# A change to a kernel

A Trainium2 kernel in Tile. Each change is traced through the code before it is run; then its result is given, and at the end why.

## The inputs

From the reference program:

~~~python
kernel_name = 'mk_xattn_ffn_d1_seqx_r4_3b9cda'
~~~

The reference program's inputs, by name, type and shape:

~~~text
x: float32 [8, 256, 512]
ctx_2048: float32 [8, 256, 512]
mask_Bx1x2048_fk1: float32 [8, 1, 512]
L0_xattn_Wq: float32 [256, 256]
L0_xattn_bq: float32 [256]
L0_xattn_Wk: float32 [256, 256]
L0_xattn_bk: float32 [256]
L0_xattn_Wv: float32 [256, 256]
L0_xattn_bv: float32 [256]
L0_ffn_router_w: float32 [8, 512]
L0_ffn_shared_gate: float32 [352, 512]
L0_ffn_shared_up: float32 [352, 512]
L0_ffn_shared_down: float32 [512, 352]
L0_ffn_w_gate: float32 [8, 352, 512]
L0_ffn_w_up: float32 [8, 352, 512]
L0_ffn_w_down: float32 [8, 512, 352]
~~~

## The kernel

This version passes the check below.

~~~python
from collections import deque
from contextlib import ExitStack
import concourse.bass as bass
import concourse.tile as tile
from concourse import mybir
from concourse.masks import make_identity, make_upper_triangular
from concourse._compat import with_exitstack
F32 = mybir.dt.float32
BF16 = mybir.dt.bfloat16
I32 = mybir.dt.int32
AF = mybir.ActivationFunctionType
ALU = mybir.AluOpType
AX = mybir.AxisListType
PSUM = bass.MemoryType.PSUM
P = 128
B, C, T = 8, 256, 512
HEADS, HD = 16, 16
E, I = 8, 352
NKC = T // P
ICH = [(0, 128), (128, 128), (256, 96)]
ECH = [(0, 128), (128, 128), (I - 128, 128)]
BIG = 1.0e6
EPS = 1e-5
NG = 4
NSTEP = 4
NB = B - 1
NS = 2 * B - 1
ROWS = NS * P
NOWHERE = 1 << 20
NT = 2 * NS + E - 1
@with_exitstack
def xattn_ffn_kernel(
    ctx: ExitStack,
    tc: tile.TileContext,
    x: bass.AP,
    src: bass.AP,
    mask: bass.AP,
    Wq: bass.AP,
    bq: bass.AP,
    Wk: bass.AP,
    bk: bass.AP,
    Wv: bass.AP,
    bv: bass.AP,
    router_w: bass.AP,
    shared_gate: bass.AP,
    shared_up: bass.AP,
    shared_down: bass.AP,
    w_gate: bass.AP,
    w_up: bass.AP,
    w_down: bass.AP,
    out: bass.AP,
):
    nc = tc.nc
    ctx.enter_context(tc.manual_schedule())
    def pool(name, bufs, **kw):
        return ctx.enter_context(tc.tile_pool(name=name, bufs=bufs, **kw))
    const = pool("const", 1)
    wts = pool("wts", 1)
    one = pool("one", 1)
    two = pool("two", 2)
    three = pool("three", 3)
    four = pool("four", 4)
    five = pool("five", 5)
    six = pool("six", 6)
    dram = pool("dram", 1, space=bass.MemoryType.DRAM)
    ps_s = pool("ps_s", 1, space=PSUM)
    ps_av = pool("ps_av", 1, space=PSUM)
    ps_m = pool("ps_m", 2, space=PSUM)
    ring = deque([1, 2, 0])
    def bank(shape, dt, name, own=False):
        ring.rotate(-1)
        i = 0 if own else ring[-1]
        if i == 0:
            return ps_m.tile(shape, dt, tag="long", name=name, bufs=1)
        if i in (3, 4):
            return ps_s.tile(shape, dt, tag=f"s{i - 2}", name=name)
        if i == 5:
            return ps_av.tile(shape, dt, tag="av", name=name)
        return ps_m.tile(shape, dt, tag="mm", name=name)
    turn = [0]
    def evacuate(dst, ps):
        turn[0] ^= 1
        if turn[0]:
            nc.vector.tensor_copy(dst, ps)
        else:
            nc.scalar.copy(dst, ps)
    S = {}
    def load_batch(b, queues=None):
        q1, q2 = queues or (nc.sync, nc.sync)
        xt = two.tile([P, 2, T], F32, tag="x", name=f"x{b}")
        q1.dma_start(out=xt, in_=x[b].rearrange("(h p) t -> p h t", p=P))
        mb = one.tile([P, T], F32, tag="mb", name=f"mb{b}")
        q2.dma_start(out=mb, in_=mask[b, 0].partition_broadcast(P))
        ct = one.tile([P, 2, T], F32, tag="ctx", name=f"ctx{b}")
        q1.dma_start(out=ct, in_=src[b].rearrange("(h p) t -> p h t", p=P))
        S[b] = {"x": xt, "mb": mb, "ctx": ct}
    def load_square(W, queue=nc.scalar):
        nat = five.tile([P, 2, C], F32, tag="acc", name="wnat")
        queue.dma_start(out=nat, in_=W.rearrange("(o p) c -> p o c", p=P))
        return nat
    S[0] = {
        "x": two.tile([P, 2, T], F32, tag="x", name="x0"),
        "mb": one.tile([P, T], F32, tag="mb", name="mb0"),
        "ctx": one.tile([P, 2, T], F32, tag="ctx", name="ctx0"),
    }
    mrow = three.tile([1, T], F32, tag="e", name="mrow")
    bflat = three.tile([2 * NG, 4, HD], F32, tag="e", name="bflat")
    rnat = three.tile([E, T], F32, tag="e", name="rnat")
    nc.sync.dma_start(out=mrow, in_=mask[0])
    wq_nat = load_square(Wq)
    for i in range(2):
        nc.sync.dma_start(out=S[0]["x"][:, i, :], in_=x[0, i * P : i * P + P, :])
    for side, bias in enumerate((bq, bk)):
        nc.scalar.dma_start(
            out=bflat[NG * side : NG * side + NG], in_=bias.rearrange("(c j d) -> c j d", j=4, d=HD)
        )
    wk_nat = load_square(Wk)
    for i in range(2):
        nc.sync.dma_start(out=S[0]["ctx"][:, i, :], in_=src[0, i * P : i * P + P, :])
    wv_nat = load_square(Wv, nc.sync)
    nc.sync.dma_start(out=rnat, in_=router_w)
    ident = const.tile([P, P], F32, name="ident")
    make_identity(nc, ident)
    rowis = const.tile([P, 32], F32, name="rowis")
    nc.vector.tensor_reduce(rowis, ident.rearrange("p (j r) -> p r j", j=4), AX.X, ALU.add)
    alpha = const.tile([P, 2, 2, NG // 2], F32, name="alpha")
    beta = const.tile([P, 2, 2], F32, name="beta")
    mine = const.tile([P, 2], F32, name="mine")
    mhalf = const.tile([P, 1], F32, name="mhalf")
    nc.gpsimd.memset(mhalf, -0.5)
    ones = const.tile([1, P], F32, name="ones")
    nc.gpsimd.memset(ones, 1.0)
    rank = const.tile([P, E], F32, name="rank")
    identb = const.tile([P, P], BF16, name="identb")
    before = const.tile([P, P], BF16, name="before")
    onesb = const.tile([P, P], BF16, name="onesb")
    base0 = const.tile([P, E], F32, name="base0")
    upto = const.tile([P, E, E], F32, name="upto")
    eights = const.tile([P, 8], F32, name="eights")
    thirds = const.tile([P, 3], F32, name="thirds")
    ncol = const.tile([P, 1], F32, name="ncol")
    tv = const.tile([P, NT], F32, name="tv")
    place0 = const.tile([P, 2, 2], F32, name="place0")
    HZ = []
    for i in range(2):
        HZ.append(const.tile([P, I], BF16, name=f"hz{i}"))
    bvb = const.tile([P, C], F32, name="bvb")
    NM = []
    for i in range(2):
        nm = const.tile([P, NSTEP, P], F32, name=f"nm{i}")
        NM.append(nm)
    xs = dram.tile([P * P, T], BF16, name="xs")
    whose = dram.tile([E * ROWS + P, 2], F32, name="whose")
    gu16 = dram.tile([E, 2, I, T], BF16, name="gu16")
    d16 = dram.tile([E, T, I], BF16, name="d16")
    zs = dram.tile([2 * ROWS, T], BF16, name="zs")
    ACC = [[dram.tile([P, T], F32, name=f"accd{b}_{tt}") for tt in range(2)] for b in range(NB - 1)]
    scattered = {}
    def scatter(to, rows, what, **bounds):
        i = nc.gpsimd.indirect_dma_start(
            to[:, :], bass.IndirectOffsetOnAxis(ap=rows, axis=0), what, None, **bounds
        ).ins
        before = scattered.setdefault(to.name, [])
        for j in before:
            tc.declare_no_dep(i, j, reason="no row is written twice")
        before.append(i)
    terms = const.tile([P, 2, 2, NG // 2], F32, name="terms")
    odd = const.tile([P, 2], F32, name="odd")
    def row_terms():
        nc.vector.tensor_reduce(odd, rowis.rearrange("p (r a) -> p a r", a=2), AX.X, ALU.add)
        nc.vector.memset(terms, 0.0)
        for a in range(2):
            r = HD * (1 - a)
            R0, R1, R2 = (rowis[:, r + i : r + i + 1] for i in range(3))
            nc.vector.tensor_reduce(mine[:, a : a + 1], rowis[:, HD * a : HD * a + HD], AX.X, ALU.add)
            nc.vector.tensor_scalar(beta[:, 0, a : a + 1], R0, -BIG, None, ALU.mult)
            nc.vector.tensor_add(beta[:, 1, a : a + 1], R0, R1)
            for R, big in ((R1, -BIG), (R0, BIG)):
                nc.vector.scalar_tensor_tensor(
                    terms[:, 0, a], R.to_broadcast([P, 2]), big, terms[:, 0, a], ALU.mult, ALU.add
                )
            nc.vector.tensor_sub(terms[:, 1, a], terms[:, 1, a], R1.to_broadcast([P, 2]))
            nc.vector.tensor_add(beta[:, 1, a : a + 1], beta[:, 1, a : a + 1], R2)
    bnat = const.tile([2 * NG, 4, 2, HD], F32, name="bnat")
    def bias_terms():
        for a in range(2):
            nc.scalar.mul(bnat[:, :, a, :], bflat, odd[: 2 * NG, a : a + 1])
        pt = ps_m.tile([P, 2, NG // 2, 2], F32, tag="long", name="pt", bufs=1)
        nc.tensor.transpose(
            pt.rearrange("p s c a -> p (s c a)"), bnat.rearrange("r j a d -> r (j a d)"), ident[: 2 * NG, : 2 * NG]
        )
        def spread_out():
            of = lambda side: pt[:, side].rearrange("p c a -> p a c")
            nc.vector.scalar_tensor_tensor(alpha[:, 0], of(0), 0.25, terms[:, 0], ALU.mult, ALU.add)
            nc.vector.tensor_add(alpha[:, 1], of(1), terms[:, 1])
        return spread_out
    WqT = wts.tile([P, 2, 2, 4, 2, HD], F32, name="WqT")
    WkT = wts.tile([P, 2, 2, 4, 2, HD], F32, name="WkT")
    WvT = wts.tile([P, 2, C], F32, name="WvT")
    def turn_square(nat, pool, tag):
        pt = pool.tile([P, 2, 2, P], F32, tag=tag, name="pt")
        for kc in range(2):
            for oh in range(2):
                nc.tensor.transpose(pt[:, kc, oh, :], nat[:, oh, kc * P : (kc + 1) * P], ident)
        return pt.rearrange("p k o c -> p k (o c)")
    guT = wts.tile([P, E, 2, NKC, I], BF16, name="guT")
    dT = wts.tile([P, E, 3, T], BF16, name="dT")
    sguT = wts.tile([P, 2, NKC, I + E], F32, name="sguT")
    sdT = wts.tile([P, 3, T], F32, name="sdT")
    def turn_router():
        nat = rnat
        pt = ps_m.tile([P, NKC, E], F32, tag="mm", name="pt")
        for kc in range(NKC):
            nc.tensor.transpose(pt[:, kc, :], nat[:, kc * P : (kc + 1) * P], ident[:E, :E])
        nc.scalar.copy(sguT[:, 1, :, I:], pt)
    def weight_thunks():
        def up_rows(W, dst, ic):
            i0, n = ICH[ic]
            nat = five.tile([P, T], F32, tag="acc", name="wnat")
            nc.sync.dma_start(out=nat[:n, :], in_=W[i0 : i0 + n, :])
            def go():
                pt = ps_m.tile([P, NKC, P], F32, tag="mm", name="pt")
                for kc in range(NKC):
                    nc.tensor.transpose(pt[:, kc, :n], nat[:n, kc * P : (kc + 1) * P], ident[:n, :n])
                nc.scalar.copy(dst[:, :, i0 : i0 + n], pt[:, :, :n])
            return go
        def down_rows(W, dst, hc):
            nat = five.tile([P, I], F32, tag="acc", name="wnat")
            nc.sync.dma_start(out=nat, in_=W[hc * P : (hc + 1) * P, :])
            def go():
                pt = ps_m.tile([P, 3, P], F32, tag="mm", name="pt")
                for ic, (i0, n) in enumerate(ICH):
                    nc.tensor.transpose(pt[:n, ic, :], nat[:, i0 : i0 + n], ident)
                cols = slice(hc * P, (hc + 1) * P)
                nc.scalar.copy(dst[:, 0:2, cols], pt[:, 0:2, :])
                nc.scalar.copy(dst[: ICH[2][1], 2, cols], pt[: ICH[2][1], 2, :])
            return go
        def of(gate, up, down, gu, d):
            for m, W in ((0, gate), (1, up)):
                for ic in range(3):
                    yield lambda W=W, m=m, ic=ic: up_rows(W, gu[:, m], ic)
            for hc in range(NKC):
                yield lambda hc=hc: down_rows(down, d, hc)
        todo = list(of(shared_gate, shared_up, shared_down, sguT, sdT))
        ahead = deque()
        def one_more():
            while todo and len(ahead) < 4:
                ahead.append(todo.pop(0)())
            ahead.popleft()()
        return [(0.5, one_more)] * len(todo)
    def expert_weights():
        flat = lambda t: t.rearrange("a c -> (a c)").rearrange("(n m) -> n m", n=16)
        def cast(e, i):
            W, to = ((w_gate, gu16[e, 0]), (w_up, gu16[e, 1]), (w_down, d16[e]))[i]
            nc.gpsimd.dma_start(out=flat(to), in_=flat(W[e]))
        def turned(e, i):
            if i < 2:
                nc.sync.dma_start_transpose(out=guT[:, e, i], in_=gu16[e, i])
            else:
                nc.sync.dma_start_transpose(out=dT[:, e, 0:2], in_=d16[e, :, : 2 * P])
                nc.sync.dma_start_transpose(out=dT[:, e, 2], in_=d16[e, :, I - P :])
                nc.gpsimd.memset(dT[: 3 * P - I, e, 2], 0.0)
        return [[lambda e=e, i=i, f=f: f(e, i) for e in range(E) for i in range(3)] for f in (cast, turned)]
    def norm_stats(row):
        mv = four.tile([P, 2], F32, tag="mv", name="mv")
        st = two.tile([P, 6], F32, tag="st", name="st")
        nc.vector.bn_stats(st, row)
        nc.vector.bn_aggr(mv, st)
        ve = two.tile([P, 1], F32, tag="ve", name="ve")
        nc.vector.tensor_scalar(ve, mv[:, 1:2], EPS, None, ALU.add)
        rs = four.tile([P, 1], F32, tag="rs", name="rs")
        nc.gpsimd.tensor_tensor(rs, ve, mhalf, ALU.pow)
        return mv, rs
    def mask_context(b, engine=nc.gpsimd):
        s = S[b]
        for i in range(2):
            engine.tensor_mul(s["ctx"][:, i, :], s["ctx"][:, i, :], s["mb"])
    def start_stats(b, i):
        s = S[b]
        s["stats", i] = norm_stats(s["x"][:, i, :])
    def start_norm(b, engine):
        s = S[b]
        s["xm"] = xm = one.tile([P, 2, T], F32, tag="xm", name=f"xm{b}")
        for i in range(2):
            mv, rs = s["stats", i]
            engine.tensor_scalar(xm[:, i, :], s["x"][:, i, :], mv[:, 0:1], rs, ALU.subtract, ALU.mult)
        for i in range(2):
            engine.tensor_mul(xm[:, i, :], xm[:, i, :], s["mb"])
    def project_v(b, only):
        if only == 0:
            V = two.tile([P, 4, HEADS // 2, 3, HD], F32, tag="V", name=f"V{b}")
            nc.gpsimd.memset(V[:, :, :, 1, :].rearrange("p s h d -> p (s h) d"), 1.0)
            S[b]["V"] = V
        V = S[b]["V"]
        ct = S[b]["ctx"]
        by_pair = lambda t: t.rearrange("p (h o d) -> p o h d", o=2, d=HD)
        for sc in (only,):
            ps = ps_m.tile([P, C], F32, tag="mm", name="psv")
            for kc in range(2):
                nc.tensor.matmul(
                    ps, ct[:, kc, sc * P : (sc + 1) * P], WvT[:, kc, :], start=(kc == 0), stop=(kc == 1)
                )
            for odd in range(2):
                nc.vector.scalar_tensor_tensor(
                    V[:, sc, :, 2 * odd, :],
                    by_pair(bvb)[:, odd], mcol[:, b * 4 + sc : b * 4 + sc + 1], by_pair(ps)[:, odd],
                    ALU.mult, ALU.add,
                )
    QK = {}
    EXTRA = {}
    def extra_rows(G, side, engine, which=(0, 1)):
        b, g = divmod(G, NG)
        if True:
            for a in which:
                t = three.tile([P, T], F32, tag="extra", name=f"extra{side}_{G + a}")
                at, be = alpha[:, side, a, g // 2 : g // 2 + 1], beta[:, side, a : a + 1]
                if engine is nc.scalar:
                    nc.scalar.activation(t, S[b]["mb"], AF.Identity, bias=be, scale=at)
                else:
                    engine.tensor_scalar(t, S[b]["mb"], at, be, ALU.mult, ALU.add)
                EXTRA[G + a, side] = t
    def project_qk(G, side, by_parts=False):
        b, g = divmod(G, NG)
        W, rhs = ((WqT, S[b]["xm"]), (WkT, S[b]["ctx"]))[side]
        ps = ps_m.tile([P, T], F32, tag="mm", name="psk" if side else "psq")
        def product(kc):
            nc.tensor.matmul(
                ps, W[:, kc, g // 2].rearrange("p j a d -> p (j a d)"), rhs[:, kc, :],
                start=(kc == 0), stop=(kc == 1),
            )
        def rows(a):
            t = four.tile([P, T], F32, tag="qk"[side], name=f"{'qk'[side]}{G + a}")
            nc.vector.scalar_tensor_tensor(
                t, ps, mine[:, a : a + 1], EXTRA.pop((G + a, side)), ALU.mult, ALU.add
            )
            QK.setdefault(G + a, []).append(t)
        if by_parts:
            return product, rows
        for i in range(2):
            product(i)
        for a in range(2):
            rows(a)
    def row_max(G, tci, half, tag="s1", later=False):
        q, k = QK[G]
        ps = ps_s.tile([P, 2, T], F32, tag=tag, name=tag)
        for jj in range(2):
            r = slice(32 * (2 * half + jj), 32 * (2 * half + jj) + 32)
            nc.tensor.matmul(ps[:, jj, :], q[r, tci * P : (tci + 1) * P], k[r, :], start=True, stop=True)
        c0 = 64 * half + HD * (1 - G % 2) + 2
        best = lambda: nc.vector.reduce_max(NM[G % 2][:, tci, c0 : c0 + 33 : 32], ps, axis=AX.X)
        if later:
            return best
        best()
    def take_max(G):
        q, _ = QK[G]
        ps = ps_m.tile([P, T], F32, tag="mm", name="psn")
        for tci in range(NSTEP):
            nc.tensor.transpose(ps[:, tci * P : (tci + 1) * P], NM[G % 2][:, tci, :], ident)
        nc.vector.tensor_sub(q, q, ps)
    ET = {}
    def exp_scores(G, sc, half, tag="s2"):
        q, k = QK[G]
        if (G, sc) not in ET:
            ET[G, sc] = {}
        ps = ps_s.tile([P, 2, T], F32, tag=tag, name="s2")
        for jj in range(2):
            r = slice(32 * (2 * half + jj), 32 * (2 * half + jj) + 32)
            nc.tensor.matmul(ps[:, jj, :], k[r, sc * P : (sc + 1) * P], q[r, :], start=True, stop=True)
        e = three.tile([P, 2, T], F32, tag="e", name="e")
        nc.scalar.activation(e, ps, AF.Exp)
        ET[G, sc][half] = e
    AVT = {}
    def attend(G, sc):
        b, g = divmod(G, NG)
        V = S[b]["V"]
        if sc == 0:
            AVT[G] = ps_av.tile([P, T], F32, tag="av", name="av")
        et = ET.pop((G, sc))
        for j in (2, 3, 0, 1):
            nc.tensor.matmul(
                AVT[G][32 * j : 32 * j + 32, :],
                V[:, sc, 2 * g + j // 2, j % 2 : j % 2 + 2, :].rearrange("p o d -> p (o d)"),
                et[j // 2][:, j % 2, :],
                start=(sc == 0),
                stop=(sc == NSTEP - 1),
            )
    UT = {}
    def divide_copy(G):
        u = one.tile([P, T], F32, tag="u", name=f"u{G}")
        nc.scalar.copy(u, AVT.pop(G))
        UT[G] = u
    OT = {}
    def divide(G):
        b, g = divmod(G, NG)
        u = UT.pop(G)
        ps = ps_m.tile([P, NSTEP, P], F32, tag="mm", name="psd")
        for tci in range(NSTEP):
            nc.tensor.transpose(ps[:, tci, :], u[:, tci * P : (tci + 1) * P], ident)
        if g % 2 == 0:
            OT[b, g // 2] = one.tile([P, NSTEP, 2, 4, HD], F32, tag="O", name=f"O{G}")
        blocks = ps.rearrange("p c (h k d) -> p (c h) k d", k=4, d=HD)
        rd = two.tile([P, 2 * NSTEP, 2, 1], F32, tag="rd16", name="rd")
        nc.vector.reciprocal(rd[:, :, :, 0], blocks[:, :, 1:3, 0])
        m = mcol[:, 4 * b : 4 * b + 4].rearrange("p (c o) -> p c o", o=1)
        by_c = rd.rearrange("p (c h) o x -> p c (h o x)", h=2)
        nc.vector.tensor_mul(by_c, by_c, m.to_broadcast([P, NSTEP, 4]))
        for o in range(2):
            nc.vector.tensor_mul(
                OT[b, g // 2][:, :, g % 2, o::2, :],
                ps.rearrange("p c (h k d) -> p c h k d", k=4, d=HD)[:, :, :, 3 * o, :],
                rd.rearrange("p (c h) o x -> p c h o x", h=2)[:, :, :, o, :].to_broadcast([P, NSTEP, 2, HD]),
            )
    def residual(b, tt):
        s = S[b]
        ps = ps_m.tile([P, T], F32, tag="mm", name="psx")
        O = OT.pop((b, tt)).rearrange("p c g j d -> p c (g j d)")
        for tci in range(NSTEP):
            nc.tensor.transpose(ps[:, tci * P : (tci + 1) * P], O[:, tci, :], ident)
        acc = five.tile([P, T], F32, tag="acc", name=f"acc{b}_{tt}")
        nc.vector.tensor_add(acc, s["x"][:, tt, :], ps)
        s["acc", tt] = acc
    def token_stats(b, tt):
        S[b]["tstats", tt] = norm_stats(S[b]["acc", tt])
    def token_norm(b, tt, engine=nc.gpsimd):
        s = S[b]
        acc = s["acc", tt]
        mv, rs = s.pop(("tstats", tt))
        xn = one.tile([P, T], F32, tag="rd", name="xn")
        engine.tensor_scalar(xn, acc, mv[:, 0:1], rs, ALU.subtract, ALU.mult)
        engine.tensor_add(acc, acc, xn)
        s["xn", tt] = xn
    LATE = {}
    def late(tag, n=4):
        if tag not in LATE:
            LATE[tag] = one.tile([P, n, T], BF16, tag=tag, name="late_" + tag)
        return LATE[tag]
    def turn_tokens(b, tt):
        s = S[b]
        xn = s.pop(("xn", tt))
        if tt == 0:
            s["xT"] = two.tile([P, NKC, C], F32, tag="xT", name=f"xT{b}")
        ps = ps_m.tile([P, NKC, P], F32, tag="mm", name="pst")
        for kc in range(NKC):
            nc.tensor.transpose(ps[:, kc, :], xn[:, kc * P : (kc + 1) * P], ident)
        cols = slice(tt * P, (tt + 1) * P)
        nc.scalar.copy(s["xT"][:, :, cols], ps)
        if (b, tt) == (B - 1, 1):
            s["xTb"] = late("xm")[:, 0, :].rearrange("p (k n) -> p k n", n=P)
            nc.vector.tensor_copy(s["xTb"], ps)
        else:
            s["xnb", tt] = two.tile([P, T], BF16, tag="xnb", name="xnb")
            (nc.vector if b == B - 1 else nc.gpsimd).tensor_copy(s["xnb", tt], xn)
    def route(b, tts=(0, 1)):
        n = len(tts)
        sm = lambda nm, k=E: one.tile([P, n, k], F32, tag=f"r{n}_" + nm, name=nm)
        wide = lambda t: t.to_broadcast([P, n, E])
        rank2 = rank.rearrange("p (o e) -> p o e", o=1).to_broadcast([P, n, E])
        both = one.tile([P, 2, n, E], F32, tag=f"r{n}_hit", name="hit")
        t = {}
        def logits():
            ps = ps_m.tile([P, n, E], F32, tag="mm", name="psr")
            for i, tt in enumerate(tts):
                cols = slice(tt * P, (tt + 1) * P)
                if "logT" in S[b]:
                    nc.tensor.transpose(ps[:, i, :], S[b]["logT"][:, cols], ident[:E, :E])
                else:
                    for kc in range(NKC):
                        nc.tensor.matmul(
                            ps[:, i, :], S[b]["xT"][:, kc, cols], sguT[:, 1, kc, I:],
                            start=(kc == 0), stop=(kc == NKC - 1),
                        )
            t["w"] = sm("w")
            nc.vector.tensor_copy(t["w"], ps)
        def shift():
            w, m = t["w"], sm("m", 1)
            nc.vector.reduce_max(m[:, :, 0], w, axis=AX.X)
            nc.vector.tensor_sub(w, w, wide(m))
            nc.scalar.activation(w, w, AF.Exp)
        def weights():
            w, m = t["w"], sm("m", 1)
            nc.vector.reduce_sum(m[:, :, 0], w, axis=AX.X)
            nc.vector.reciprocal(m, m)
            nc.vector.tensor_mul(w, w, wide(m))
        def pick(i):
            left = t["w"] if i == 0 else t["left"]
            best = sm("best", 1)
            t[i] = hit = both[:, i]
            nc.vector.reduce_max(best[:, :, 0], left, axis=AX.X)
            nc.vector.tensor_tensor(hit, left, wide(best), ALU.is_equal)
            nc.vector.tensor_mul(hit, hit, rank2)
        def first(i):
            first, hit = sm("first", 1), t[i]
            nc.vector.reduce_max(first[:, :, 0], hit, axis=AX.X)
            nc.vector.tensor_tensor(hit, hit, wide(first), ALU.is_equal)
            if i == 0:
                t["left"] = sm("left")
                nc.vector.scalar_tensor_tensor(t["left"], hit, -2.0, t["w"], ALU.mult, ALU.add)
        def combine():
            nc.vector.tensor_add(t[0], t[0], t[1])
            comb16 = one.tile([P, n, E], BF16, tag=f"r{n}_comb16", name="comb16")
            nc.vector.tensor_mul(comb16, t["w"], t[0])
            S[b]["comb"] = comb = sm("comb")
            nc.vector.tensor_scalar(comb, comb16, 0.5, None, ALU.mult)
        def of_choice(x):
            return x.rearrange("p (o t) e -> p o t e", o=1).to_broadcast([P, 2, n, E])
        def share():
            w16 = one.tile([P, n, E], BF16, tag=f"r{n}_comb16", name="comb16")
            nc.vector.tensor_copy(w16, t["w"])
            part = one.tile([P, 2, n, E], F32, tag=f"r{n}_part", name="part")
            nc.vector.scalar_tensor_tensor(part, both, 0.5, of_choice(w16), ALU.mult, ALU.mult)
            t["who"] = who = two.tile([P, 2, n, 2], F32, tag=f"r{n}_who", name="who")
            nc.vector.reduce_sum(who[:, :, :, 1], part, axis=AX.X)
            nc.vector.tensor_scalar(
                who[:, :, :, 0], place0[:, :, tts[0] : tts[0] + n], float(b * C), None, ALU.add
            )
            t["h16"] = h16 = one.tile([P, n, E], BF16, tag=f"r{n}_h16", name="h16")
            nc.vector.tensor_add(h16, t[0], t[1])
        def count():
            h16 = t["h16"]
            ps = ps_m.tile([P, n + 1, E], F32, tag="mm", name="psc")
            for i in range(n + 1):
                for j in range(min(i + 1, n)):
                    nc.tensor.matmul(
                        ps[:, i], before if i == j else onesb, h16[:, j], start=(j == 0), stop=(j == min(i, n - 1))
                    )
            start = NEXT[0]
            t["row"] = row = sm("row")
            nc.vector.tensor_tensor(
                row, ps[:, :n], start.rearrange("p (o e) -> p o e", o=1).to_broadcast([P, n, E]), ALU.add
            )
            NEXT[0] = two.tile([P, E], F32, tag="r_next", name="next")
            nc.vector.tensor_add(NEXT[0], start, ps[:, n])
        def place():
            part = one.tile([P, 2, n, E], F32, tag=f"r{n}_part", name="part")
            nc.vector.tensor_mul(part, both, of_choice(t["row"]))
            pos = one.tile([P, 2, n], F32, tag=f"r{n}_pos", name="pos")
            nc.vector.reduce_sum(pos, part, axis=AX.X)
            at = two.tile([P, 2, n], I32, tag=f"r{n}_at", name="at")
            nc.vector.tensor_copy(at, pos)
            for i, tt in enumerate(tts):
                for c in range(2):
                    scatter(xs, at[:, c, i : i + 1], S[b]["xnb", tt][:, :])
                    scatter(whose, at[:, c, i : i + 1], t["who"][:, c, i])
        ends = [combine] if (b, tts) == (B - 1, (1,)) else [share, count, place]
        return [
            (0.0, go) for go in (
                logits, shift, weights, lambda: pick(0), lambda: first(0), lambda: pick(1), lambda: first(1), *ends
            )
        ]
    PACKED = (NT + 7) // 8
    THIRDS = (NT + 2) // 3
    NEXT = [base0]
    M = {}
    def expert_map():
        sm = lambda nm, n: one.tile([P] + n, F32, tag="m_" + nm, name=nm)
        t = {}
        row8 = lambda x: x.rearrange("p (o e) -> p o e", o=1)
        col = lambda x: x.rearrange("p (n o) -> p n o", o=1)
        def tiles():
            n = t["n"] = sm("n", [E])
            nc.vector.tensor_sub(n, NEXT[0], base0)
            full = sm("wide", [E, NS])
            thr = row8(tv[:, :NS]).to_broadcast([P, E, NS])
            nc.vector.tensor_scalar(n, n, 1.0 / P, None, ALU.mult)
            nc.vector.tensor_tensor(full, col(n).to_broadcast([P, E, NS]), thr, ALU.is_gt)
            nc.vector.reduce_sum(n, full, axis=AX.X)
        def ends():
            part = sm("part", [E, E])
            nc.vector.tensor_mul(part, upto, row8(t["n"]).to_broadcast([P, E, E]))
            t["end"] = end = sm("end", [E])
            nc.vector.reduce_sum(end, part, axis=AX.X)
            t["shift"] = shift = sm("shift", [E])
            nc.vector.tensor_sub(shift, end, t["n"])
            nc.vector.scalar_tensor_tensor(shift, shift, float(P), base0, ALU.mult, ALU.subtract)
        def experts():
            t["past"] = past = sm("wide", [NT, E - 1])
            nc.vector.tensor_tensor(
                past, row8(t["end"][:, : E - 1]).to_broadcast([P, NT, E - 1]),
                col(tv).to_broadcast([P, NT, E - 1]), ALU.is_le,
            )
            e = sm("e", [PACKED, 8])
            nc.vector.memset(e, 0.0)
            nc.vector.reduce_sum(e.rearrange("p a i -> p (a i)")[:, :NT], past, axis=AX.X)
            nc.vector.tensor_mul(e, e, row8(eights).to_broadcast([P, PACKED, 8]))
            M["e"] = ei = one.tile([P, PACKED], I32, tag="m_ei", name="ei")
            p = sm("p", [PACKED])
            nc.vector.reduce_sum(p, e, axis=AX.X)
            nc.vector.tensor_copy(ei, p)
        def rows():
            step = sm("step", [E - 1])
            nc.vector.tensor_sub(step, t["shift"][:, 1:], t["shift"][:, : E - 1])
            past = t["past"]
            nc.vector.tensor_mul(past, past, row8(step).to_broadcast([P, NT, E - 1]))
            r3 = sm("r", [THIRDS, 3])
            nc.vector.memset(r3, 0.0)
            r = M["r"] = r3.rearrange("p a i -> p (a i)")[:, :NT]
            nc.vector.reduce_sum(r, past, axis=AX.X)
            nc.vector.scalar_tensor_tensor(r, tv, float(P), r, ALU.mult, ALU.subtract)
            nc.vector.tensor_scalar(r, r, float(E * ROWS), None, ALU.min)
            packed = sm("r3", [THIRDS, 3])
            nc.vector.tensor_mul(packed, r3, row8(thirds).to_broadcast([P, THIRDS, 3]))
            p = sm("p3", [THIRDS])
            nc.vector.reduce_sum(p, packed, axis=AX.X)
            M["row"] = ri = one.tile([P, THIRDS], I32, tag="m_ri", name="ri")
            nc.vector.tensor_copy(ri, p)
        return [(0.0, f) for f in (tiles, ends, experts, rows)]
    def expert_tiles():
        XT, HT = {}, {}
        AHEAD = 3
        ROW, EIGHT = [], []
        def fetch(t):
            if t >= NT:
                return
            if t == 0:
                ROW.extend(numbers(M["row"], THIRDS, mybir.EngineType.SP, P**3 - 1))
            v = ROW[t // 3]
            row = (v // P ** (t % 3)) % P * P if t % 3 else v % P * P
            XT[t] = late("ctx")[:, t % 4, :].rearrange("p (k n) -> p k n", n=P)
            nc.sync.dma_start_transpose(out=XT[t], in_=xs[bass.ds(row, P), :])
        def whom():
            n = E * NS + 1
            rows = one.tile([P, P, 2], F32, tag="m_rows", name="rows")
            nc.sync.dma_start(out=rows[:n], in_=whose.rearrange("(n p) w -> n p w", p=P))
            pick = one.tile([P, NT], F32, tag="m_pick", name="pick")
            nc.vector.tensor_scalar(pick[:n], M["r"][:n], ncol[:n], None, ALU.is_equal)
            def go():
                ps = bank([P, 2, NT], F32, "pwho")
                for w in range(2):
                    nc.tensor.matmul(ps[:, w], rows[:n, :, w], pick[:n], start=True, stop=True)
                M["to"] = to = one.tile([P, NT], I32, tag="m_to", name="to")
                nc.vector.tensor_copy(to, ps[:, 0])
                M["weight"] = weight = one.tile([P, NT], F32, tag="m_weight", name="weight")
                nc.vector.tensor_copy(weight, ps[:, 1])
            M["whom"] = go
        flat = lambda W: W.rearrange("p e a b c -> p (e a b c)" if len(W.shape) == 5 else "p e a b -> p (e a b)")
        GU, DN = (2 * NKC * I, flat(guT)), (3 * T, flat(dT))
        FIRST = {}
        def numbers(what, n, engine, top):
            why = "experts and rows are bounded where they are counted"
            _, v = nc.values_load_multi_w_load_instructions(
                what[0:1, 0:n], engines=(engine,), min_val=0, max_val=top,
                skip_runtime_bounds_check_because=why,
            )
            return v
        def experts():
            EIGHT.extend(numbers(M["e"], PACKED, mybir.EngineType.PE, 8**8 - 1))
        def weights_of(t, W, n, at):
            per, cols = W
            if t >= NT:
                at += (t - NT) * per
                return cols[:, at : at + n]
            if (t, per) not in FIRST:
                v, i = EIGHT[t // 8], t % 8
                first = nc.tensor.to_reg(((v // 8**i) % 8 if i else v % 8) * per)
                FIRST[t, per] = nc.tensor.snap(
                    first, min_val=0, max_val=(E - 1) * per, guaranteed_mod_val=0, out_of_modulus=per
                )
            return cols[:, bass.ds(FIRST[t, per] + at, n)]
        def gate_up_of(t):
            xT = XT.pop(t) if t < NT else S[B - 1]["xTb"]
            pg = bank([P, I], F32, "eg")
            pu = bank([P, I], F32, "eu")
            for m, ps in ((0, pg), (1, pu)):
                for kc in range(NKC):
                    nc.tensor.matmul(
                        ps, xT[:, kc, :], weights_of(t, GU, I, (m * NKC + kc) * I),
                        start=(kc == 0), stop=(kc == NKC - 1),
                    )
            th = two.tile([P, I], F32, tag="th", name="eth")
            nc.scalar.activation(th, pg, AF.Tanh, scale=0.5)
            nc.vector.scalar_tensor_tensor(HZ[t % 2], th, 1.0, pu, ALU.add, ALU.mult)
            fetch(t + AHEAD)
        def turn_h(t):
            ps = bank([P, 3, P], BF16 if t < NT else F32, "pht")
            for ic, (i0, n) in enumerate(ECH):
                h = HZ[t % 2][:, i0 : i0 + n]
                if t < NT:
                    nc.tensor.transpose(ps[:, ic, :], h, identb)
                else:
                    nc.tensor.matmul(ps[:, ic, :], h, M["diag"][:, t - NT, :], start=True, stop=True)
            HT[t] = two.tile([P, 3, P], BF16, tag="hT", name="hT")
            if t < NT:
                evacuate(HT[t], ps)
            else:
                nc.scalar.copy(HT[t], ps)
        def down_of(t):
            ht = HT.pop(t)
            if t == NT:
                M["sum"] = bank([P, T], F32, "sum", True)
            ps = bank([P, T], F32, "ey") if t < NT else M["sum"]
            for ic in range(3):
                nc.tensor.matmul(
                    ps, ht[:, ic, :], weights_of(t, DN, T, ic * T),
                    start=(t <= NT and ic == 0), stop=(t in (t if t < NT else -1, NT + E - 1) and ic == 2),
                )
            if t < NT:
                y = (late("mb", 2)[:, t % 5, :] if t % 5 < 2 else late("xm")[:, t % 5 - 1, :])
                nc.scalar.activation(y, ps, AF.Copy, scale=M["weight"][:, t : t + 1])
                scatter(zs, M["to"][:, t : t + 1], y, bounds_check=2 * ROWS - 1, oob_is_err=False)
        def stream(first, end):
            todo = []
            for t in range(first, end + 2):
                if t < end:
                    todo.append((1.3, lambda t=t: gate_up_of(t)))
                if first + 2 <= t:
                    todo.append((0.7, lambda t=t: down_of(t - 2)))
                if first + 1 <= t <= end:
                    todo.append((0.2, lambda t=t: turn_h(t - 1)))
            return todo
        def weighted():
            M["diag"] = diag = one.tile([P, E, P], BF16, tag="u", name="diag")
            for e in range(E):
                nc.vector.tensor_scalar(diag[:, e, :], identb, S[B - 1]["comb"][:, 0, e : e + 1], None, ALU.mult)
        def added():
            acc = S[B - 1]["acc", 1]
            nc.vector.tensor_add(acc, acc, M["sum"])
        return lambda: [fetch(t) for t in range(AHEAD)], whom, experts, weighted, stream(0, NT + E), added
    def give_back():
        halves = [(b, tt) for b in range(B) for tt in range(2)][:NS]
        room = deque(
            [four.tile([P, T], F32, tag=tag, name="again") for tag in "qk" for _ in range(3)]
        )
        for _ in range(3):
            e = three.tile([P, 2, T], F32, tag="e", name="again2")
            room.extend(e[:, i, :] for i in range(2))
        byrow = zs.rearrange("(c r) t -> r c t", c=2)
        Z = {}
        for i in range(2):
            z = two.tile([P, 3, 2, T], BF16, tag="V", name="z3")
            Z.update((3 * i + j, z[:, j]) for j in range(3))
        def again(b, tt):
            S[b]["acc", tt] = a = room.popleft()
            nc.gpsimd.dma_start(out=a, in_=ACC[b][tt])
        def results(n):
            if n not in Z:
                Z[n] = three.tile([P, 2, T], BF16, tag="extra", name="z")
            nc.sync.dma_start(out=Z[n], in_=byrow[n * P : (n + 1) * P])
        def add(n, c):
            b, tt = halves[n]
            a = S[b]["acc", tt]
            nc.vector.tensor_add(a, a, Z[n][:, c, :])
            if c == 1 and b < B - 1:
                nc.gpsimd.dma_start(out=out[b, tt * P : (tt + 1) * P, :], in_=a)
        n = range(NS)
        return (
            deque(lambda of=of: again(*of) for of in halves[: 2 * (NB - 1)]),
            deque(lambda i=i: results(i) for i in n), deque(lambda i=i, c=c: add(i, c) for i in n for c in range(2)),
        )
    def shared_units(b, own):
        s, t = S[b], {}
        n = ICH[2][1]
        more = E if b < B - 1 else 0
        def product(ps, m, ic, more=0):
            i0, n = ICH[ic]
            return [
                lambda kc=kc: nc.tensor.matmul(
                    ps, sguT[:, m, kc, i0 : i0 + n + more], s["xT"][:, kc, :], start=(kc == 0), stop=(kc == NKC - 1)
                )
                for kc in range(NKC)
            ]
        def gate():
            th = two.tile([P, 2, C], F32, tag="th", name="th")
            nc.scalar.activation(th, t[0], AF.Tanh, scale=0.5)
            t["th"] = th
        def first():
            nc.vector.scalar_tensor_tensor(t["h"][:, 0:2, :], t["th"], 1.0, t[1], ALU.add, ALU.mult)
        def rest(m):
            if m == 0:
                t["h"] = one.tile([P, 3, C], F32, tag="hs", name="h")
                t["gu"] = bank([P, 2, C], F32, "pgu", own)
                return product(t["gu"][:n, m, :], m, 2)
            return product(t["gu"][: n + more, m, :], m, 2, more)
        def last():
            th = two.tile([P, C], F32, tag="th", name="th")
            nc.scalar.activation(th[:n, :], t["gu"][:n, 0, :], AF.Tanh, scale=0.5)
            nc.vector.scalar_tensor_tensor(t["h"][:n, 2, :], th[:n, :], 1.0, t["gu"][:n, 1, :], ALU.add, ALU.mult)
            if more:
                s["logT"] = logT = one.tile([E, C], F32, tag="logT", name="logT")
                nc.scalar.copy(logT, t["gu"][n : n + E, 1, :])
        def part(m, ic):
            if ic == 0:
                t[m] = bank([P, 2, C], F32, "pg" if m == 0 else "pu", own)
            return product(t[m][:, ic, :], m, ic)
        def fine(begin, end=None):
            todo = []
            def go(kc):
                if kc == 0:
                    todo.extend(begin())
                todo[kc]()
                if kc == NKC - 1 and end:
                    end()
            return [(0.43, lambda kc=kc: go(kc)) for kc in range(NKC)]
        def down(tt, ic):
            i0, n = ICH[ic]
            if ic == 0:
                t["y"] = bank([P, T], F32, "psy", own)
            nc.tensor.matmul(
                t["y"], t["h"][:n, ic, tt * P : (tt + 1) * P], sdT[:n, ic, :], start=(ic == 0), stop=(ic == 2)
            )
            if ic == 2:
                acc = s["acc", tt]
                nc.vector.scalar_tensor_tensor(acc, t["y"], 0.5, acc, ALU.mult, ALU.add)
                if b < NB - 1:
                    nc.sync.dma_start(out=ACC[b][tt], in_=acc)
                if b == B - 1:
                    nc.sync.dma_start(out=out[b, tt * P : (tt + 1) * P, :], in_=acc)
        return (
            fine(lambda: rest(0)) + fine(lambda: rest(1), last)
            + fine(lambda: part(0, 0)) + fine(lambda: part(0, 1), gate)
            + fine(lambda: part(1, 0)) + fine(lambda: part(1, 1), first)
            + [(0.86, lambda tt=tt, ic=ic: down(tt, ic)) for tt in range(2) for ic in range(3)]
        )
    last = B * NG
    LEAD = 2
    STEPS = 8 * NG
    SHARED = [
        (8, 1), (9, 3), (10, 1), (11, 3),
        (13, 3), (15, 3), (16, 1), (21, 1),
        (24, 1), (26, 1), (27, 1), (28, 1), (29, 4),
        (31, 2), (STEPS, 1), (STEPS + 5, 2), (STEPS + 7, 1),
    ]
    SOONER = [
        (8, 2), (9, 2), (10, 1), (11, 3),
        (13, 1), (15, 2), (17, 2), (19, 2), (21, 1), (23, 2), (25, 2), (26, 1), (27, 1), (28, 1), (29, 1),
    ]
    def spread(plan, items, at):
        items = [go for _, go in items]
        for n, count in at:
            while len(plan) <= n:
                plan.append([])
            for _ in range(count):
                plan[n].append(items.pop(0))
        assert not items
    def busy(n):
        for _ in range(n):
            nc.tensor.transpose(idle, ident, ident)
    idle = ps_av.tile([P, P], F32, tag="av", name="idle")
    def square(nat, dst, scale, *where):
        pt = turn_square(nat, *where)
        for kc in range(2):
            for a in range(2):
                by_row = pt[:, kc, :].rearrange("p (c a j d) -> p c a j d", c=2, a=2, j=4)[:, :, a]
                at = dst[:, kc, :, :, a, :]
                if scale == 1.0:
                    nc.scalar.copy(at, by_row)
                else:
                    nc.scalar.mul(at, by_row, scale)
    s0 = S[0]
    s0["xm"] = one.tile([P, 2, T], F32, tag="xm", name="xm0")
    def shifted(i):
        mv, rs = s0["stats", i]
        nc.vector.scalar_tensor_tensor(
            s0["xm"][:, i, :], s0["x"][:, i, :], mv[:, 0:1], s0["mb"], ALU.subtract, ALU.mult
        )
    def scaled(i):
        nc.scalar.mul(s0["xm"][:, i, :], s0["xm"][:, i, :], s0["stats", i][1])
    row_terms()
    busy(8)
    ps = ps_m.tile([P, T], F32, tag="mm", name="psm")
    nc.tensor.matmul(ps, ones, mrow, start=True, stop=True)
    nc.scalar.copy(s0["mb"], ps)
    busy(7)
    start_stats(0, 0)
    shifted(0)
    square(wq_nat, WqT, 0.25, ps_s, "s2")
    spread_out = bias_terms()
    busy(8)
    start_stats(0, 1)
    scaled(0)
    spread_out()
    shifted(1)
    square(wk_nat, WkT, 1.0, ps_s, "s1")
    busy(6)
    extra_rows(0, 0, nc.scalar, (0,))
    nc.vector.tensor_scalar(s0["xm"][:, 1, :], s0["xm"][:, 1, :], s0["stats", 1][1], None, ALU.mult)
    mask_context(0, nc.vector)
    q_part, q_rows = project_qk(0, 0, True)
    k_part, k_rows = project_qk(0, 1, True)
    q_part(0)
    busy(4)
    q_part(1)
    wv = turn_square(wv_nat, ps_s, "s2")
    extra_rows(0, 1, nc.scalar, (0,))
    q_rows(0)
    for kc in range(2):
        k_part(kc)
    k_rows(0)
    busy(8)
    nc.scalar.copy(WvT, wv)
    extra_rows(0, 0, nc.scalar, (1,))
    extra_rows(0, 1, nc.scalar, (1,))
    q_rows(1)
    for nm in NM:
        nc.gpsimd.memset(nm, 0.0)
    for e in range(E):
        nc.gpsimd.memset(rank[:, e : e + 1], float(E - e))
    nc.gpsimd.tensor_copy(identb, ident)
    make_upper_triangular(nc, before, 1.0, diag=False)
    nc.gpsimd.memset(onesb, 1.0)
    nc.gpsimd.memset(upto, 0.0)
    for e in range(E):
        nc.gpsimd.memset(base0[:, e : e + 1], float(ROWS * e))
        nc.gpsimd.memset(upto[:, e, : e + 1], 1.0)
    for i in range(8):
        nc.gpsimd.memset(eights[:, i : i + 1], float(8**i))
    for i in range(3):
        nc.gpsimd.memset(thirds[:, i : i + 1], float(P ** (i - 1)))
    nc.gpsimd.iota(ncol, [[0, 1]], channel_multiplier=P, allow_small_or_imprecise_dtypes=True)
    nc.gpsimd.iota(tv, [[1, NT]], channel_multiplier=0, allow_small_or_imprecise_dtypes=True)
    nc.gpsimd.iota(place0, [[ROWS, 2], [P, 2]], channel_multiplier=1, allow_small_or_imprecise_dtypes=True)
    mnat = five.tile([B * 4, P], F32, tag="acc", name="mnat")
    nc.sync.dma_start(out=mnat, in_=mask.rearrange("b o (c p) -> (b o c) p", p=P))
    mcol = const.tile([P, B * 4], F32, name="mcol")
    nc.sync.dma_start(out=bvb, in_=bv.partition_broadcast(P))
    weights = weight_thunks()
    for r in range(8):
        row_max(0, r // 2, r % 2, ("s1", "s2")[r % 2])
        if r % 2:
            weights.pop(0)[1]()
        else:
            busy(1 if r else 0)
        if r == 0:
            k_rows(1)
            pt = ps_m.tile([P, B * 4], F32, tag="long", name="pt", bufs=1)
            nc.tensor.transpose(pt, mnat, ident[: B * 4, : B * 4])
            nc.scalar.copy(mcol, pt)
        elif r == 1:
            turn_router()
    best = row_max(1, 0, 0, "s1", True)
    busy(2)
    take_max(0)
    best()
    project_v(0, 0)
    casts, turns = expert_weights()
    V_AT = [(2, 5), (2, 7), (3, 1), (3, 3)]
    blank = two.tile([P, T], BF16, tag="xnb", name="blank")
    nc.gpsimd.memset(blank, 0.0)
    nobody = five.tile([P, E * NS + 1, 2], F32, tag="acc", name="nobody")
    nc.gpsimd.memset(nobody, float(NOWHERE))
    def clear(e):
        rows = ROWS if e < E - 1 else ROWS + P
        nc.sync.dma_start(
            out=xs[e * ROWS : e * ROWS + rows, :].rearrange("(n p) t -> p n t", p=P),
            in_=blank.rearrange("p (o t) -> p o t", o=1).to_broadcast([P, rows // P, T]),
        )
        if e == 0:
            nc.sync.dma_start(out=whose.rearrange("(p n) w -> p n w", p=P), in_=nobody)
    FFN = {4: residual, 5: token_stats, 6: token_norm, 7: turn_tokens}
    later = []
    extra_rows(2, 0, nc.gpsimd)
    for b in range(B):
        plan = later + [[] for _ in range(STEPS - len(later))]
        if b == 0:
            spread(plan, [(1.0, lambda e=e: clear(e)) for e in range(E)], [(16 + 2 * e, 1) for e in range(E)])
            spread(plan, weights, [(11, 1), (13, 1), (15, 1), (27, 1), (29, 1), (31, 1)])
        if 1 <= b <= 4:
            for n in range(6):
                plan[5 * n + 1].append(casts.pop(0))
        if 2 <= b <= 5:
            for n in range(6):
                plan[5 * n + 3].append(turns.pop(0))
        if 0 < b:
            short = route(b - 1)
        if 0 < b < B - 1:
            spread(plan, short, [(n, 1) for n in (12, 13, 14, 15, 16, 17, 18, 20, 21, 22)])
            spread(plan, shared_units(b - 1, True), SHARED)
        elif b == B - 1:
            spread(plan, short, [(12, 2), (13, 2), (14, 2), (15, 2), (16, 1), (17, 1)])
            units = shared_units(b - 1, True)
            spread(plan, units[:24], SOONER)
            units = units[24:]
            sorted_last = route(b, (0,)) + expert_map()
            fetch, whom, experts, weighted, tiles, added = expert_tiles()
            spread(plan, sorted_last, [(23, 1), (24, 1), (25, 2), (26, 3), (27, 2), (28, 2), (29, 2), (30, 1)])
            plan[30] += [whom, fetch]
        later = plan[STEPS:]
        plan = plan[:STEPS]
        for g in range(NG):
            G = NG * b + g
            for h in range(8):
                st, half = divmod(h, 2)
                short = G == 0 and h < 6
                R = 8 * (G + 1) + h + LEAD - short
                if (G or h) and R // 8 < last:
                    row_max(R // 8, (R % 8) // 2, R % 2)
                exp_scores(G, st, half if short else 1 - half, "s2" if R // 8 < last else ("s1", "s2")[h % 2])
                if G == 0 and h == 0:
                    row_max(1, 0, 1)
                if half == 0 and st > 0:
                    attend(G, st - 1)
                if G > 0 and h == 0:
                    attend(G - 1, NSTEP - 1)
                    divide_copy(G - 1)
                if h == 8 - LEAD and G + 1 < last:
                    take_max(G + 1)
                if G > 0:
                    pb, pg = divmod(G - 1, NG)
                    if h == 1 + pg % 2:
                        divide(G - 1)
                    if pg % 2 == 1:
                        if b == pb == B - 1 and h == 5:
                            token_norm(pb, 0, nc.vector)
                        elif h + (b == pb == B - 1) in FFN:
                            FFN[h + (b == pb == B - 1)](pb, pg // 2)
                if g == 0 and h == 6 and b + 1 < B:
                    load_batch(b + 1)
                if g == 1 and h == 0 and b + 1 < B:
                    mask_context(b + 1)
                if g == 1 and h in (2, 3) and b + 1 < B:
                    start_stats(b + 1, h - 2)
                if g == 1 and h == 5 and b + 1 < B:
                    start_norm(b + 1, nc.gpsimd)
                if b == 0 and g == 0 and h in (0, 5, 7):
                    project_v(0, (0, 5, 7).index(h) + 1)
                if (g, h) in V_AT and b + 1 < B:
                    project_v(b + 1, V_AT.index((g, h)))
                if g % 2 == 1 and h == 7 and G + 3 < last:
                    extra_rows(G + 3, 0, nc.gpsimd)
                if g % 2 == 0 and h == 1 and G + 2 < last:
                    extra_rows(G + 2, 1, nc.gpsimd)
                if g % 2 == 0 and h in (1, 3) and G + 2 < last:
                    project_qk(G + 2, h // 2)
                for go in plan[8 * g + h]:
                    go()
                if G == 0 and h == 5:
                    row_max(1, 3, 1)
    tiles, units = deque(tiles), deque(units)
    def some(todo, n):
        for _ in range(min(n, len(todo))):
            todo.popleft()[1]()
    attend(last - 1, NSTEP - 1)
    divide_copy(last - 1)
    ring.extend([3, 4, 5])
    some(units, 2)
    divide(last - 1)
    some(units, 1)
    residual(B - 1, 1)
    token_stats(B - 1, 1)
    experts()
    some(units, 3)
    some(tiles, 3)
    M["whom"]()
    token_norm(B - 1, 1, nc.vector)
    some(tiles, 3)
    turn_tokens(B - 1, 1)
    short = deque(route(B - 1, (1,)) + [(0.0, weighted)])
    again, results, adds = give_back()
    n = 2
    while n <= NT:
        some(tiles, 3)
        n += 1
        if n >= 4:
            some(short, 1)
        if n % 3 == 0 and again:
            again.popleft()()
    assert not short and not again
    todo = shared_units(B - 1, False)
    todo = list(tiles) + [(0.0, added)] + [
        (sum(us for us, _ in todo[i : i + n]), lambda fs=todo[i : i + n]: [f() for _, f in fs])
        for i, n in [(4 * k, 4) for k in range(6)] + [(24, 3), (27, 3)]
    ]
    done, due = 0.0, 6.5
    ring.remove(0)
    for i, (us, go) in enumerate(todo):
        go()
        done += us
        if i == 0:
            for _ in range(9):
                results.popleft()()
        while adds and done > due:
            due += 0.82
            adds.popleft()()
            if results and len(adds) % 2 == 0:
                results.popleft()()
        if i == len(todo) - 3:
            while adds:
                adds.popleft()()
_INS = [
    "x", "ctx_2048", "mask_Bx1x2048_fk1",
    "L0_xattn_Wq", "L0_xattn_bq", "L0_xattn_Wk", "L0_xattn_bk", "L0_xattn_Wv", "L0_xattn_bv",
    "L0_ffn_router_w", "L0_ffn_shared_gate", "L0_ffn_shared_up", "L0_ffn_shared_down",
    "L0_ffn_w_gate", "L0_ffn_w_up", "L0_ffn_w_down",
]
_OUTS = [((B, C, T), "float32")]
def kernel(**inputs):
    import numpy as _np
    import concourse.bacc as _bacc
    import concourse.tile as _tile
    from concourse import mybir as _mybir
    from concourse.bass_utils import run_bass_kernel_spmd as _run
    nc = _bacc.Bacc("TRN2", target_bir_lowering=False, num_devices=1)
    arrays, args = {}, []
    for name in _INS:
        a = _np.ascontiguousarray(inputs[name])
        arrays[f"in_{name}_dram"] = a
        args.append(nc.dram_tensor(f"in_{name}_dram", a.shape, _mybir.dt.from_np(a.dtype), kind="ExternalInput").ap())
    for i, (shape, dtype) in enumerate(_OUTS):
        dt = _mybir.dt.from_np(_np.dtype(dtype))
        args.append(nc.dram_tensor(f"out_{i}_dram", shape, dt, kind="ExternalOutput").ap())
    with _tile.TileContext(nc) as tc:
        xattn_ffn_kernel(tc, *args)
    r = _run(nc, [arrays], core_ids=[0])
    got = tuple(r.results[0][f"out_{i}_dram"] for i in range(len(_OUTS)))
    return got[0]
~~~

## The check

Each version is built for the chip and then run in the instruction-level simulator with its race detector on. The run must end, and the outputs must be finite and agree with the reference within bounds. A version can fail by a data race, a semaphore race, a deadlock, NaN or inf, wrong values, a read of memory that it has not written, or a refusal by the build. The simulator fills memory that was never written with NaN and refuses most reads of bytes that still belong to an earlier tile. Tile gives a tile its slot at its first write; tiles of one tag take their slots in the order in which the code first writes them, while other ready work may be reordered; a deadlock over slots is found when the kernel is built.

## Change 1, to the kernel above

~~~diff
--- before.py
+++ after.py
@@ -831,9 +831,9 @@
             for _ in range(count):
                 plan[n].append(items.pop(0))
         assert not items
-    def busy(n):
+    def busy(n, into=None):
         for _ in range(n):
-            nc.tensor.transpose(idle, ident, ident)
+            nc.tensor.transpose(into or idle, ident, ident)
     idle = ps_av.tile([P, P], F32, tag="av", name="idle")
     def square(nat, dst, scale, *where):
         pt = turn_square(nat, *where)
@@ -1024,6 +1024,7 @@
                     go()
                 if G == 0 and h == 5:
                     row_max(1, 3, 1)
+                    busy(3, ps_m.tile([P, P], F32, tag="long", name="idle", bufs=1))
     tiles, units = deque(tiles), deque(units)
     def some(todo, n):
         for _ in range(min(n, len(todo))):
~~~

### Trace

1. The diff, hunk by hunk.
 - Hunk 1: `busy(n, into=None)` now writes `into or idle`. It touches the TensorE transposes only, in the `av` bank by default.
 - Hunk 2: after `row_max(1, 3, 1)` at `G == 0 and h == 5`, a new `[P, P]` F32 tile is made with `ps_m`, tag `long`, `bufs=1`, and three transposes of `ident` are written into it. Nothing reads it.

2. Existing calls: `busy(8)`, `busy(7)`, `busy(8)`, `busy(6)`, `busy(4)`, `busy(8)`, `busy(1 if r else 0)` and `busy(2)` all leave `into` as None. `None or idle` yields `idle` without testing the truth of `idle`. `idle` is assigned before the first call, `busy(8)` after `row_terms()`. These calls issue the same instructions as before.

3. The new call: can `into or idle` choose `idle` by mistake? That would be serious, since by `h == 5` the `av` bank holds `AVT[0]`, first written by `attend(0, 0)` at `h == 2`. `into` is a tile object. An object without a truth method is true, and a length taken from the first dimension would be 128, also true. Nothing printed gives the tile an elementwise truth test. On the printed lines the target is the new tile.

4. Space in PSUM. Before the change: `s1` and `s2` are `[P, 2, T]` F32, 4096 bytes, 2 banks each; `av` 1 bank; `mm` 2 banks; `long` 1 bank. The sum is 8. The new tile needs 128 * 4 = 512 bytes and shares the `long` slot, whose largest tile, `[P, 2, C]` F32, is 2048 bytes. The total stays at 8 banks.

5. Who holds `long` at that point? In code order the writers are:
 - `pt` in `bias_terms`, last read by the two instructions of `spread_out()`.
 - `pt` at `r == 0`, last read by `nc.scalar.copy(mcol, pt)`.
 - the new tile at b=0, g=0, h=5.
 - `t["gu"]` from `shared_units(0, True)`, whose first plan entry is step 8 of b=1.

 Is some `own=True` bank open at b=0? `spread(plan, shared_units(b - 1, True), SHARED)` stands under `0 < b < B - 1`, so none is. `ring` is used only through `bank`, and non-own calls come from the expert tiles and the last shared units, after the batch loop.

6. Could the slot deadlock? The new tile waits for the ScalarE copy of `mcol`. That copy depends on a transpose of `mnat`, loaded by DMA, and on no later PE work. `project_v(0, 0)`, earlier on the path, already needs `mcol`. The new tile's last accessor is its third transpose, so its release waits on PE alone. The first `gu` write at b=1 comes later on PE. No cycle forms.

7. Is a write into the bank unordered against a reader? The prior reader is ScalarE on the `mcol` tile, and the slot handover makes the new transposes wait for it. The next user is a PE matmul. The Trainium skill's TensorE page says matmuls start and complete in program order. Its PSUM page warns about different row tiles writing one bank: the new transposes use all 128 rows, and `gu` contracts over 128 rows, so both use the full row tile. The adjacent `row_max(1, 3, 1)` uses row strips at partitions 64 and 96, but it writes `s1`. The next `exp_scores` writes `s2`. Neither is the `long` bank.

8. Written bits: the fp32 transposes leave bits set in `long`. Does `gu` accumulate onto identity values? `product` uses `start=(kc == 0)` for m=0 and again for m=1, each group completing before the next begins, so the first matmul of each overwrites. In `t[0]`, `t[1]` and `t["y"]` every group likewise starts with `start`. Only `t["gu"][:n]` and `[n : n + E, 1]` are read, all written. The stale identity is never visible.

9. Operand legality: output F32 in PSUM, `ident` F32 `[128, 128]` in SBUF as data and identity. This is the form the earlier `busy` uses, and `ident` is complete from `make_identity` and never rewritten. The repeated name `idle` sits in another pool; `pt` is likewise used under several pools and tags.

10. Neighbours on PE: the three transposes stand between step 5 and step 6, where `take_max(1)` and `exp_scores(0, 3, ...)` follow. They only delay these; no value or semaphore target depends on the delay in the printed code.

11. Weighing: no fault was met. The riskiest new access is the first transpose into `long`, over the tile that `nc.scalar.copy(mcol, pt)` reads; the slot wait from `bufs=1` closes it, and `start=(kc == 0)` closes what remains for `gu`. The residual risk is the truth value of a tile in `into or idle`. The forecast is a pass.

Verdict before the run: it passes the check (chance of passing: 93 in 100).

### Result

The version passed the check. It also gave the right result on a Trainium2 chip.

## Why change 1 passed

A near version deadlocked:

~~~text
DeadlockException: Deadlock detected!
Tile ctx1_586 (needed by I-587, InstDMACopy from kernel.py::95) is waiting for a slot of tag 'ctx' of pool 'one' (bufs=1); all of that tag's slots are held by ctx0_94.
Tile av_508 (needed by I-509, InstMatmult from kernel.py::380) is waiting for a slot of tag 'av' (without tag= or offset=, a tile's tag is its name) of pool 'ps_av' (bufs=1); all of that tag's slots are held by idle_169.
If the tiles on a line above must be live at the same time, raise bufs= for their tag or give some of them another tag.
  line 1101, in kernel: with _tile.TileContext(nc) as tc:
~~~

From that version to this one:

~~~diff
--- before.py
+++ after.py
@@ -832,7 +832,7 @@
                 plan[n].append(items.pop(0))
         assert not items
-    def busy(n):
+    def busy(n, into=None):
         for _ in range(n):
-            nc.tensor.transpose(idle, ident, ident)
+            nc.tensor.transpose(into or idle, ident, ident)
     idle = ps_av.tile([P, P], F32, tag="av", name="idle")
     def square(nat, dst, scale, *where):
@@ -1025,5 +1025,5 @@
                 if G == 0 and h == 5:
                     row_max(1, 3, 1)
-                    busy(3)
+                    busy(3, ps_m.tile([P, P], F32, tag="long", name="idle", bufs=1))
     tiles, units = deque(tiles), deque(units)
     def some(todo, n):
~~~

The extra warm-up transposes could most easily have broken over the tile they write. `av` has one slot (`ps_av`, `bufs=1`), first held by `idle`. At `G == 0`, `h == 2`, `attend(0, 0)` first writes `AVT[0]` in that slot, so every access to `idle` must come earlier.

The near version called `busy(3)` at `h == 5`. `idle` then had accessors after the matmul that needed its slot. That matmul waited for `idle` to be released, and the release waited for transposes behind it on TensorE. The message names this: `av_508`, needed by I-509 (`InstMatmult`), waits for the slot held by `idle_169`. The `ctx1_586` line is likely a consequence, since the remaining readers of `ctx0` depend on the stalled TensorE work.

Here `busy(3, ps_m.tile([P, P], F32, tag="long", name="idle", bufs=1))` makes a fresh tile through `into or idle`. Its slot was last held by `pt`, whose last reader, `nc.scalar.copy(mcol, pt)`, needs nothing later. The next tile in `long` is `t["gu"]` at plan step 8 of b=1, after these transposes. That product starts with `start=(kc == 0)`, so the identity values are overwritten wherever it writes, and only written parts are read.

The deciding rule, that under `manual_schedule` a one-slot tile must have no access behind its successor's first write on the same engine, comes from the stated slot behaviour and the message.

The trace in hindsight. Step 6 decided it, with step 5's list of holders: the `long` slot frees without any later TensorE work. Step 3 rightly marked a fall-back to `idle` as serious after `attend(0, 0)`, but did not say how it would fail; the near version shows a deadlock over the `av` slot.

Step 5 is false in "`ring` is used only through `bank`": `ring.extend([3, 4, 5])` and `ring.remove(0)` also change it. Both stand after the batch loop, so its conclusion holds.

Step 3 rested on a guess about the truth value of a tile object, which step 11 kept as the remaining doubt. The pass settles it: had `idle` been chosen, the build would have met the near version's deadlock.

To carry over. When a change adds a later write to a long-lived scratch tile in a one-slot tag, check whether another tile of that tag is first written in between. If a fresh tile in another tag is used instead, check that the previous holder's last reader needs nothing issued behind the new write.
